# A change to a kernel

A Trainium2 kernel in Tile for eight cores. Each change is traced through the code before it is run; then its result is given, and at the end why.

## The inputs

From the reference program:

~~~python
kernel_name = 'mk_prb_d1_jaxref_r8_db2e30'
~~~

The reference program's inputs, by name, type and shape, before any split over the cores:

~~~text
L0_attn_x: bfloat16 [32, 256, 128]
L0_attn_ln1_g: bfloat16 [128]
L0_attn_ln1_b: bfloat16 [128]
L0_attn_ln2_g: bfloat16 [128]
L0_attn_ln2_b: bfloat16 [128]
L0_attn_rms_in_w: bfloat16 [128]
L0_attn_Wq: bfloat16 [128, 128]
L0_attn_Wk: bfloat16 [128, 128]
L0_attn_Wv: bfloat16 [128, 256]
L0_attn_conv_q_w: bfloat16 [128, 4]
L0_attn_conv_k_w: bfloat16 [128, 4]
L0_attn_conv_v_w: bfloat16 [256, 4]
L0_attn_Wa: bfloat16 [128, 4]
L0_attn_dt_bias: bfloat16 [4]
L0_attn_A_log: bfloat16 [4]
L0_attn_Wb: bfloat16 [128, 4]
L0_attn_Wg: bfloat16 [128, 256]
L0_attn_o_norm_w: bfloat16 [64]
L0_attn_Wo: bfloat16 [256, 128]
L0_attn_W2: bfloat16 [128, 128]
L0_attn_b2: bfloat16 [128]
L0_ffn_shared_up: bfloat16 [2, 64, 128]
L0_ffn_shared_down: bfloat16 [2, 128, 64]
L0_ffn_routed_up: bfloat16 [16, 64, 128]
L0_ffn_routed_down: bfloat16 [16, 128, 64]
L0_ffn_router_w: bfloat16 [16, 128]
~~~

## The kernel

This version passes the check below. Parts that the changes do not touch are left out, as marked.

~~~python
import numpy as np
import ml_dtypes
import concourse.bass as bass
import concourse.tile as tile
from concourse import mybir
from concourse.replica_groups import get_cc_xor_peer_info
BF = mybir.dt.bfloat16
F32 = mybir.dt.float32
I32 = mybir.dt.int32
ALU = mybir.AluOpType
ACT = mybir.ActivationFunctionType
AX = mybir.AxisListType
PSUM = bass.MemoryType.PSUM
DRAM = bass.MemoryType.DRAM
LEVELS = (1, 2, 4, 8, 16, 32)
def input_shard_spec():
    return {"L0_attn_x": (("core_a", "core_b", "hbm"), None, None)}
def _consts():
    p = np.arange(128)
    q = np.arange(128)
    parts = {}
    parts["ident"] = np.eye(128)
    same = (p[:, None] // 64) == (q[None, :] // 64)
    parts["msj"] = same & (p[:, None] > q[None, :])
    parts["mcum"] = same & (p[:, None] <= q[None, :])
    i64 = np.arange(64)
    parts["mle"] = (p[:, None] % 64) <= i64[None, :]
    parts["neg"] = np.where(same & (q[None, :] >= p[:, None]), 0.0, -30000.0)
    parts["i64"] = (p[:, None] % 64) == i64[None, :]
    parts["i32"] = (p[:, None] % 32) == np.arange(32)[None, :]
    parts["chunk"] = (p[:, None] // 64) == np.arange(2)[None, :]
    lv = []
    for m in LEVELS:
        blk = np.arange(32) // m
        i = p % 64
        ok = ((i[:, None] // (2 * m)) == blk[None, :]) & ((i[:, None] % (2 * m)) >= m)
        diag = i[:, None] == (blk * 2 * m + np.arange(32) % m)[None, :]
        lv.append(np.where(ok, -1.0, 0.0) + diag)
    parts["lmask"] = np.concatenate(lv, 1)
    offs, cols, o = {}, [], 0
# ... lines 41 to 45 left out
def kernel(tc, ins, outs):
    import contextlib
    nc = tc.nc
    V, S, G, T, SY = nc.vector, nc.scalar, nc.gpsimd, nc.tensor, nc.sync
    carr, coff = _consts()
    cdram = nc.inline_tensor(carr, name="own_consts")
    low = np.tile((15 - np.arange(16)).astype(np.int32)[None, :], (128, 1))
    ldram = nc.inline_tensor(low, name="own_low")
    edram = nc.inline_tensor(np.tile(np.eye(128), (1, 8)).astype(ml_dtypes.bfloat16), name="own_eye")
    I = {k[3:]: v for k, v in ins.items()}
    NT = 8
    HV = (0, 1)
    es = contextlib.ExitStack()
    with es:
        cp = es.enter_context(tc.tile_pool(name="cp", bufs=1))
        dr = es.enter_context(tc.tile_pool(name="dr", bufs=1, space=DRAM))
        pp = [es.enter_context(tc.tile_pool(name="pp%d" % f, bufs=2, space=PSUM)) for f in HV]
        px = [es.enter_context(tc.tile_pool(name="px%d" % f, bufs=1, space=PSUM)) for f in HV]
        pf = es.enter_context(tc.tile_pool(name="pf", bufs=2, space=PSUM))
        def sb(shape, dt=BF, name=None, tag=None):
            return cp.tile(shape, dt, name=name, tag=tag or name)
        def two(shape, dt=BF, name=None):
            return [sb(shape, dt, name=name + str(f)) for f in HV]
        def dps(f, dt=F32, n=512):
            return pp[f].tile([128, n], dt, name="dps%d" % f, tag="dps%d" % f)
        def xps(f):
            return px[f].tile([128, 512], F32, name="xps%d" % f, tag="xps%d" % f)
        def fps(dt=F32, n=512):
            return pf.tile([128, n], dt, name="fps", tag="fps")
        def rsqrt(v, y, tmp, out=None):
            V.tensor_scalar(y.bitcast(I32), v.bitcast(I32), 1, None, ALU.logical_shift_right)
            V.tensor_scalar(y.bitcast(I32), y.bitcast(I32), -1.0, float(0x5F3759DF), ALU.mult, ALU.add)
            for it in range(2):
                V.tensor_tensor(tmp, y, y, ALU.mult)
                V.scalar_tensor_tensor(tmp, tmp, -0.5, v, ALU.mult, ALU.mult)
                V.scalar_tensor_tensor(y if out is None or it == 0 else out, tmp, 1.5, y, ALU.add, ALU.mult)
# ... lines 82 to 89 left out
        S.dma_start(out=cst[:], in_=cdram[:, :])
        C = {k: cst[:, o:o + n] for k, (o, n) in coff.items()}
        ident = C["ident"]
        def row_bcast(src, n, name, eng, dt=BF):
            t = sb([128, n], dt, name=name)
            eng.dma_start(out=t[:], in_=src[:].unsqueeze(0).to_broadcast([128, n]))
            return t
        g4 = sb([128, 4, 128], name="g4")
        SY.dma_start(out=g4[:], in_=I["attn_ln1_g"][:].unsqueeze(0).unsqueeze(0).to_broadcast([128, 4, 128]))
        b4 = sb([128, 4, 128], name="b4")
        S.dma_start(out=b4[:], in_=I["attn_ln1_b"][:].unsqueeze(0).unsqueeze(0).to_broadcast([128, 4, 128]))
        wqkv = sb([128, 512], name="wqkv")
        cw = sb([128, 512, 4], name="cw")
        rmsw = sb([128, 1], name="rmsw")
        SY.dma_start(out=rmsw[:], in_=I["attn_rms_in_w"][:].unsqueeze(1))
# ... lines 105 to 110 left out
        SY.dma_start(out=wgab[:, 256:260], in_=I["attn_Wa"][:, :])
        SY.dma_start(out=wgab[:, 260:264], in_=I["attn_Wb"][:, :])
        dtb = row_bcast(I["attn_dt_bias"], 4, "dtb", SY)
        alog = row_bcast(I["attn_A_log"], 4, "alog", SY)
        SY.dma_start(out=wgab[:, 0:256], in_=I["attn_Wg"][:, :])
        rw = sb([16, 128], name="rw")
        SY.dma_start(out=rw[:], in_=I["ffn_router_w"][:, :])
        lowc = sb([128, 16], I32, name="lowc")
        SY.dma_start(out=lowc[:], in_=ldram[:, :])
        upn = sb([128, 9, 128], name="upn")
        SY.dma_start(out=upn[:, 0, :], in_=I["ffn_shared_up"][:, :, :].rearrange("s e h -> (s e) h"))
        SY.dma_start(out=upn[:, 1:9, :], in_=I["ffn_routed_up"][:, :, :].rearrange("(a b) e h -> (b e) a h", b=2))
        dnn = sb([128, 18, 64], name="dnn")
        SY.dma_start(out=dnn[:, 0:2, :], in_=I["ffn_shared_down"][:, :, :].rearrange("s h e -> h s e"))
        SY.dma_start(out=dnn[:, 2:18, :], in_=I["ffn_routed_down"][:, :, :].rearrange("s h e -> h s e"))
        TT = [two([128, 2, 4, 128], name="TT%d_" % h) for h in range(4)]
        XB = [[two([128, 4, 128], name="X%d_%d_" % (k, h)) for h in range(4)] for k in range(2)]
        eye4 = edram[:, 0:512].rearrange("p (a i) -> p a i", a=4)
        for k in range(3):
            for f in HV:
                for h in range(4):
                    SY.dma_start(out=TT[h][f][:, 0] if k == 0 else XB[k - 1][h][f][:], in_=eye4)
        X2 = []
        wo = sb([128, 2, 128], name="wo")
        SY.dma_start(out=wo[:], in_=I["attn_Wo"][:, :].rearrange("(a p) d -> p a d", p=128))
        w2 = sb([128, 128], name="w2")
        SY.dma_start(out=w2[:], in_=I["attn_W2"][:, :])
        onw = sb([128, 1], name="onw")
        SY.dma_start(out=onw[0:64, :], in_=I["attn_o_norm_w"][:].unsqueeze(1))
        SY.dma_start(out=onw[64:128, :], in_=I["attn_o_norm_w"][:].unsqueeze(1))
        g2 = sb([128, 1], name="g2")
        SY.dma_start(out=g2[:], in_=I["attn_ln2_g"][:].unsqueeze(1))
        lb2 = sb([128, 1], name="lb2")
        SY.dma_start(out=lb2[:], in_=I["attn_ln2_b"][:].unsqueeze(1))
        b2 = sb([1, 128], name="b2")
        SY.dma_start(out=b2[:], in_=I["attn_b2"][:].unsqueeze(0))
# ... lines 147 to 162 left out
        wtap = sb([128, 4, 512], name="wtap")
# ... lines 164 to 170 left out
        qkv = two([128, 4, 512], name="qkv")
        gs = two([128, 2, 512], name="gs")
        g_all = sb([128, 8, 4], name="g_bf")
        g_bf = [g_all[:, 0:4, :], g_all[:, 4:8, :]]
# ... lines 175 to 177 left out
        last = [None] * 6
        def htile(n, off=3):
            c = (n % 2) * 128 + off
            return hT[n // 4][:, (n % 4) // 2, c:c + 128]
        def norms(f):
# ... lines 183 to 213 left out
            if f == 1:
                S.activation(al[:], alog[:], ACT.Exp)
            return mv, s12
        def xnorm(f, mv, s12):
            for n in range(4):
                G.tensor_scalar(xn[f][:, n, :], x[f][:, n, :], mv[:, n, 0:1], s12[:, 0, n:n + 1], ALU.subtract, ALU.mult)
            ps = fps(BF, 512)
            for n in range(4):
                T.transpose(ps[:, n * 128:(n + 1) * 128], xn[f][:, n, :], ident)
            S.activation(xnT[f][:].rearrange("p n t -> p (n t)"), ps[:], ACT.Copy)
        D = [two([128, 512], name="D%d_" % h) for h in range(4)]
        ab = xps(0)
        zs = {k: sb([128, 8, 8], F32, name="z_" + k) for k in ("z", "a", "w", "y", "e", "d")}
        def gates():
            z, za, w1, y0, ey, dn = (zs[k] for k in ("z", "a", "w", "y", "e", "d"))
            for n in range(8):
                T.matmul(ab[:, n * 8:(n + 1) * 8], htile(n), wgab[:, 256:264], start=True, stop=True)
            V.tensor_tensor(z[:], ab[:, 0:64].rearrange("p (n k) -> p n k", n=8), dtb8[:].unsqueeze(1).to_broadcast([128, 8, 8]), ALU.add)
            V.scalar_tensor_tensor(za[:], z[:], -1.0, z[:], ALU.mult, ALU.max)
            S.activation(za[:], za[:], ACT.Exp, scale=-1.0)
            V.tensor_scalar(w1[:], za[:], 2.0, None, ALU.add)
            V.reciprocal(w1[:], w1[:])
            V.scalar_tensor_tensor(y0[:], za[:], 2.0, w1[:], ALU.mult, ALU.mult)
            e = S.activation(ey[:], y0[:], ACT.Exp)
            V.scalar_tensor_tensor(dn[:], za[:], 1.0, ey[:], ALU.add, ALU.add)
            V.scalar_tensor_tensor(ey[:], za[:], 1.0, ey[:], ALU.add, ALU.subtract)
            V.reciprocal(dn[:], dn[:])
            V.scalar_tensor_tensor(ey[:], ey[:], 2.0, dn[:], ALU.mult, ALU.mult)
            V.scalar_tensor_tensor(ey[:], za[:], 0.02, ey[:], ALU.is_ge, ALU.mult)
            V.tensor_tensor(y0[:], y0[:], ey[:], ALU.add)
            V.scalar_tensor_tensor(z[:], z[:], 0.0, y0[:], ALU.max, ALU.add)
            V.scalar_tensor_tensor(g_all[:], z[:, :, 0:4], -1.0, al[:].unsqueeze(1).to_broadcast([128, 8, 4]), ALU.mult, ALU.mult)
            return e
        def sums(f):
            gflat = g_bf[f].rearrange("p n h -> p (n h)")
            cg = dps(f)
            T.matmul(cg[:, 0:16], C["mcum"], gflat, start=True, stop=True)
            T.matmul(cg[:, 16:32], C["msj"], gflat, start=True, stop=True)
            S.activation(eG[f][:, 0:32], cg[:, 0:32], ACT.Exp)
            rhsD = [sb([128, 4, 64], name="rhsD%d_%d" % (h, f)) for h in range(4)]
            for h in range(4):
                (G if h % 2 else V).tensor_tensor(
                    rhsD[h][:], C["mle"].unsqueeze(1).to_broadcast([128, 4, 64]),
                    g_bf[f][:, :, h:h + 1].to_broadcast([128, 4, 64]), ALU.mult)
            return rhsD
        def decay(f, rhsD):
            for h in range(4):
                ps = dps(f)
                T.matmul(ps[:], C["msj"], rhsD[h][:].unsqueeze(2).to_broadcast([128, 4, 2, 64]), start=True, stop=False)
                T.matmul(ps[:], ident, C["neg"].unsqueeze(1).to_broadcast([128, 4, 128]), start=False, stop=True)
                S.activation(D[h][f][:], ps[:], ACT.Exp)
        ediag = two([128, 8, 32], F32, name="ediag")
        gexp = two([128, 16, 32], name="gexp")
        def chunk_prep(f):
            G.tensor_copy(gexp[f][:], g_bf[f].rearrange("p n h -> p (n h)").unsqueeze(2).to_broadcast([128, 16, 32]))
        def chunk_decay(f):
            cg = dps(f)
            for n in range(4):
                T.matmul(cg[:, 2 * n:2 + 2 * n], gexp[f][:, 4 * n:4 * n + 4, :].rearrange("p h k -> p (h k)"), C["chunk"], start=True, stop=True)
            last[1] = S.activation(eG[f][:, 32:40], cg[:, 0:8], ACT.Exp)
            G.tensor_tensor(ediag[f][:], eG[f][:, 32:40].unsqueeze(2).to_broadcast([128, 8, 32]),
                            C["i32"].unsqueeze(1).to_broadcast([128, 8, 32]), ALU.mult)
        def silu2(dst, ps):
            last[3] = S.activation(dst, ps[:], ACT.Silu)
        def project(f):
            for n in range(4):
                ps = dps(f)
                for i in range(4):
                    T.matmul(ps[:], htile(4 * f + n, i), wtap[:, i, :], start=(i == 0), stop=(i == 3))
                silu2(qkv[f][:, n, :], ps)
        th = [sb([128, 512], F32, name="th%d" % k) for k in range(2)]
        def gate_proj(f):
            for a in range(2):
                ps = fps()
                T.matmul(ps[:], wgab[:, a * 128:(a + 1) * 128], hT[f][:, :, 3:259], start=True, stop=True)
                t = th[a]
                S.activation(t[:], ps[:], ACT.Tanh, scale=0.5)
                V.scalar_tensor_tensor(gs[f][:, a, :], t[:], 1.0, ps[:], ALU.add, ALU.mult)
        kn = two([128, 4, 128], name="kn")
        qn = two([128, 4, 128], name="qn")
        qg = two([128, 4, 128], name="qg")
        kT = two([128, 4, 128], name="kT")
        qT_ = two([128, 4, 128], name="qT_")
        R = two([128, 4, 4, 96], name="R")
        PK = two([128, 4, 4, 192], name="PK")
        Lb = [two([128, 4, 128], name="Lb%d_" % h) for h in range(4)]
        def l2(f):
            qsq = sb([128, 4, 256], name="qsq%d" % f, tag="sq%d" % f)
            V.tensor_tensor(qsq[:], qkv[f][:, :, 0:256], qkv[f][:, :, 0:256], ALU.mult)
            ss = sb([128, 4, 8], F32, name="ss%d" % f)
            V.tensor_reduce(ss[:], qsq[:].rearrange("p n (h d) -> p n h d", d=32), axis=AX.X, op=ALU.add)
            V.tensor_scalar(ss[:], ss[:], 1e-6, None, ALU.add)
            rs = sb([128, 4, 8], F32, name="rs%d" % f)
            tr = sb([128, 4, 8], F32, name="tr%d" % f)
            rsqrt(ss[:], rs[:], tr[:])
            cq = sb([128, 4, 4], F32, name="cq%d" % f)
            V.tensor_scalar(cq[:], rs[:, :, 0:4], 32.0 ** -0.5, None, ALU.mult)
            return cq, rs
        def hv(t, a):
            return t[:, :, a:a + 128].rearrange("p n (h d) -> p n h d", d=32)
        def hb(c, d=32):
            return c.unsqueeze(3).to_broadcast([128, 4, 4, d])
        def scale(f, cq, rs):
            eGi = eG[f][:, 0:16].rearrange("p (n h) -> p n h", n=4)
            eGd = eG[f][:, 16:32].rearrange("p (n h) -> p n h", n=4)
            ck = sb([128, 4, 4], F32, name="ck%d" % f)
            V.tensor_tensor(ck[:], rs[:, :, 4:8], sbeta[f], ALU.mult)
            V.tensor_tensor(hv(kn[f], 0), hv(qkv[f], 128), hb(ck[:]), ALU.mult)
            ps = px[f].tile([128, 512], BF, name="kps%d" % f, tag="xps%d" % f)
            for n in range(4):
                T.transpose(ps[:, n * 128:(n + 1) * 128], kn[f][:, n, :], ident)
            last[0] = S.activation(kT[f][:].rearrange("p n t -> p (n t)"), ps[:], ACT.Copy)
            ckd = sb([128, 4, 4], F32, name="ckd%d" % f)
            V.tensor_tensor(ckd[:], ck[:], eGd, ALU.mult)
            ckd2 = sb([128, 2, 4, 4], F32, name="ckd2%d" % f)
            V.tensor_tensor(ckd2[:].rearrange("p c n h -> p c (n h)"),
                            ckd[:].rearrange("p n h -> p (n h)").unsqueeze(1).to_broadcast([128, 2, 16]),
                            C["chunk"].unsqueeze(2).to_broadcast([128, 2, 16]), ALU.mult)
            ckg = sb([128, 4, 4], F32, name="ckg%d" % f)
            V.scalar_tensor_tensor(ckg[:], ck[:], -1.0, eGi, ALU.mult, ALU.mult)
            cqg = sb([128, 4, 4], F32, name="cqg%d" % f)
            V.tensor_tensor(cqg[:], cq[:], eGi, ALU.mult)
            return cqg, ckd2, ckg
        def pool_copies(f, cq, cqg, ckd2, ckg):
            G.tensor_tensor(hv(qn[f], 0), hv(qkv[f], 0), hb(cq[:]), ALU.mult)
            G.tensor_tensor(R[f][:, :, :, 0:32].rearrange("p h n d -> p n h d"), hv(qkv[f], 128), hb(ckg[:]), ALU.mult)
            G.tensor_tensor(R[f][:, :, :, 32:96].rearrange("p h n d -> p n h d"),
                            qkv[f][:, :, 256:512].rearrange("p n (h d) -> p n h d", d=64), hb(sbeta[f], 64), ALU.mult)
            G.tensor_tensor(hv(qg[f], 0), hv(qkv[f], 0), hb(cqg[:]), ALU.mult)
            for c in range(2):
                G.tensor_tensor(PK[f][:, :, :, 128 + 32 * c:160 + 32 * c].rearrange("p h n d -> p n h d"),
                                hv(qkv[f], 128), hb(ckd2[:, c]), ALU.mult)
        def q_transpose(f):
            ps = dps(f, BF, 512)
            for n in range(4):
                T.transpose(ps[:, n * 128:(n + 1) * 128], qn[f][:, n, :], ident)
            S.activation(qT_[f][:].rearrange("p n t -> p (n t)"), ps[:], ACT.Copy)
        def kq(f, h, which):
            r = slice(32 * h, 32 * h + 32)
            ps = dps(f)
            for n in range(4):
                T.matmul(ps[:, n * 128:(n + 1) * 128], kT[f][r, n, :], (qT_ if which else kT)[f][r, n, :],
                         start=(n == 0), stop=True, skip_group_check=True, tile_position=(32 * h, 0))
            dst = PK[f][:, h, :, 0:128] if which else Lb[h][f][:]
            V.tensor_tensor(dst, ps[:].rearrange("p (n i) -> p n i", n=4),
                            D[h][f][:].rearrange("p (n i) -> p n i", n=4), ALU.mult)
            if not which:
                last[4 + f] = G.affine_select(out=dst, in_=dst, pattern=[[0, 4], [-1, 128]], compare_op=ALU.not_equal, fill=1.0, base=0, channel_multiplier=1)
        gB = sb([128, 8, 1024], name="gB")
        def router():
            ps = fps()
            rps = fps(BF, 1024)
            T.transpose(rps[:, 0:16], rw[:], ident[0:16, 0:16])
            rwT = sb([128, 16], name="rwT")
            V.tensor_copy(rwT[:], rps[:, 0:16])
            for n in range(NT):
                T.matmul(ps[:, n * 16:(n + 1) * 16], xnT[n // 4][:, n % 4, :], rwT[:], start=True, stop=True)
            lg = ps[:, 0:128].rearrange("p (n r) -> p n r", n=NT)
            mx = sb([128, NT], F32, name="mx")
            V.tensor_reduce(mx[:], lg, axis=AX.X, op=ALU.max)
            ee = sb([128, NT, 16], F32, name="ee")
            V.tensor_tensor(ee[:], lg, mx[:].unsqueeze(2).to_broadcast([128, NT, 16]), ALU.subtract)
            last[2] = S.activation(ee[:], ee[:], ACT.Exp)
            es_ = sb([128, NT], F32, name="es")
            V.tensor_reduce(es_[:], ee[:], axis=AX.X, op=ALU.add)
            V.reciprocal(es_[:], es_[:])
            eu = sb([128, NT, 16], F32, name="eu")
            V.tensor_scalar(eu[:].bitcast(I32), ee[:].bitcast(I32), -16, None, ALU.bitwise_and)
            V.tensor_tensor(eu[:].bitcast(I32), eu[:].bitcast(I32), lowc[:].unsqueeze(1).to_broadcast([128, NT, 16]), ALU.bitwise_or)
            m8 = sb([128, NT, 8], F32, name="m8")
            for n in range(NT):
                V.max(m8[:, n, :], eu[:, n, :])
            V.tensor_tensor(eu[:], eu[:], m8[:, :, 3:4].to_broadcast([128, NT, 16]), ALU.is_ge)
            V.tensor_tensor(ee[:], ee[:], eu[:], ALU.mult)
            gt = sb([128, NT, 16], name="gt")
            V.tensor_tensor(gt[:], ee[:], es_[:].unsqueeze(2).to_broadcast([128, NT, 16]), ALU.mult)
            gps = fps(BF, 1024)
            for n in range(NT):
                T.transpose(gps[0:16, n * 128:(n + 1) * 128], gt[:, n, :], ident)
            gT = sb([16, 1024], name="gT")
            V.tensor_copy(gT[:], gps[0:16, :])
            gdr = dr.tile([16, 1024], BF, name="gdr")
            SY.dma_start(out=gdr[:], in_=gT[:])
            gview = gdr[:].rearrange("(a b) t -> b a t", b=2)
            for e in range(2):
                G.dma_start(out=gB[e * 64:(e + 1) * 64, :, :],
                             in_=gview[e].unsqueeze(0).to_broadcast([64, 8, 1024]))
        def cols(t, m, second):
            v = t.rearrange("p n (b s j) -> p (n b) s j", s=2, j=m)
            return v[:, :, 1 if second else 0, :]
        def level(lv, f, h, xp):
            m = LEVELS[lv]
            nb = 32 // m
            lm = C["lmask"][:, lv * 32:(lv + 1) * 32].rearrange("p (b j) -> p b j", j=m)
            end = m == 32
            tt = TT[h][f]
            X = tt[:, 0] if lv == 0 else X2[f][:, 4 * h:4 * h + 4, :] if lv == 3 else XB[lv % 2][h][f][:]
            ps = xp[:, (h % 2) * 256:(h % 2) * 256 + 256]
            for n in range(4):
                src = ident.unsqueeze(1) if lv == 0 else tt[:, 0, n:n + 1, :]
                T.matmul(ps[:, n * 64:(n + 1) * 64], Lb[h][f][:, n, :], cols(src, m, False),
                         start=True, stop=True, skip_group_check=True)
            yield
            xf = cols(X, m, False)
            V.tensor_tensor(xf.rearrange("p (g b) j -> p g b j", b=nb),
                            ps.rearrange("p (g b j) -> p g b j", b=nb, j=m),
                            lm.unsqueeze(1).to_broadcast([128, 8, nb, m]), ALU.mult)
            if lv == 0:
                ps = dps(f, BF, 512)
                for n in range(4):
                    T.transpose(ps[:, n * 128:(n + 1) * 128], X[:, n, :], ident)
                S.activation(tt[:, 1].rearrange("p n i -> p (n i)"), ps[:], ACT.Copy)
                return
            ps = dps(f)
            for n in range(4):
                if not end:
                    T.matmul(ps[:, n * 64:(n + 1) * 64], tt[:, 1, n, :], cols(X[:, n:n + 1, :], m, False),
                             start=True, stop=True, skip_group_check=True)
                T.matmul(ps[:, 256 + n * 64:256 + (n + 1) * 64], X[:, n, :], cols(tt[:, 1, n:n + 1, :], m, True),
                         start=True, stop=True, skip_group_check=True)
            if end:
                S.activation(cols(tt[:, 1], m, True), ps[:, 256:512].rearrange("p (n j) -> p n j", j=m), ACT.Copy)
            else:
                base = tt[:].rearrange("p a n i -> p (a n i)")
                sel = bass.AP(base.tensor, base.offset, [list(base.ap[0]), [512 + m, 2], [2 * m, 8 * nb], [1, m]])
                S.activation(sel, ps[:].rearrange("p (a n j) -> p a n j", a=2, j=m), ACT.Copy)
            if lv in (1, 2):
                SY.dma_start(out=X, in_=eye4)
        def levels():
            for lv in range(6):
                for u in range(2):
                    for f in HV:
                        xp = xps(f)
                        run(level(lv, f, 2 * u, xp), level(lv, f, 2 * u + 1, xp))
                for f in HV:
                    if lv == 1:
                        q_transpose(f)
                    if lv in (2, 3):
                        for h in (2 * lv - 4, 2 * lv - 3):
                            kq(f, h, 1)
        Z = [sb([128, 4, 512], name="Z%d" % f, tag="qkv%d" % f)[:].rearrange("p a b -> p (a b)")[:, 0:1536].rearrange("p (h n d) -> p h n d", h=4, n=4) for f in HV]
        qT = two([128, 4, 128], name="qT")
        AT = two([128, 4, 2, 32], name="AT")
        Sb = two([128, 2, 3, 64], name="Sb")
        og = two([128, 2, 4, 128], name="og")
        osq = [sb([128, 2, 4, 128], name="osq%d" % f, tag="sq%d" % f) for f in HV]
        x1 = two([128, 4, 128], F32, name="x1")
        mines = two([128, 512], name="mines")
        done = []
        def back(f, n0, K):
            nt, tl = slice(n0, n0 + K), "%d_%d" % (f, n0)
            ns = range(n0, n0 + K)
            nb = K // 2
            hs = 4 // K
            for h0 in range(0, 4, hs):
                ps = dps(f)
                for h in range(h0, h0 + hs):
                    for n in ns:
                        o = ((h - h0) * K + n - n0) * 96
                        T.matmul(ps[:, o:o + 96], TT[h][f][:, 1, n, :], R[f][:, h, n, :],
                                 start=(o == 0), stop=True, skip_group_check=True)
                S.activation(Z[f][:, h0:h0 + hs, nt, :].rearrange("p h n d -> p h (n d)"),
                             ps[:, 0:384].rearrange("p (h d) -> p h d", h=hs), ACT.Copy)
            yield
            pB = xps(f)
            first = True
            for c, cn in ((0, ns), (1, ns[::2])):
                for k, n in enumerate(cn):
                    o = c * 64 * K + k * 64
                    for h in range(4):
                        T.matmul(pB[32 * h:32 * h + 32, o:o + 64], PK[f][:, h, n, 128 + 32 * c:160 + 32 * c], Z[f][:, h, n, 32:96],
                                 start=first, stop=True, skip_group_check=True, tile_position=(0, 32 * h))
                    first = False
            for m0 in range(n0, n0 + K, 2):
                ps = dps(f)
                for k in range(2):
                    n = m0 + k
                    T.matmul(ps[:, k * 192:k * 192 + 128], qg[f][:, n, :], ident, start=(k == 0), stop=False, skip_group_check=True)
                    for h in range(4):
                        T.matmul(ps[32 * h:32 * h + 32, k * 192:(k + 1) * 192], Z[f][:, h, n, 0:32], PK[f][:, h, n, :],
                                 start=False, stop=True, skip_group_check=True, tile_position=(0, 32 * h))
                pv = ps[:, 0:384].rearrange("p (n d) -> p n d", d=192)
                V.tensor_tensor(AT[f][:, m0:m0 + 2].rearrange("p n c d -> p n (c d)"), pv[:, :, 128:192],
                                ediag[f][:, 2 * m0:2 * m0 + 4, :].rearrange("p (n c) d -> p n (c d)", c=2), ALU.add)
                S.activation(qT[f][:, m0:m0 + 2, :], pv[:, :, 0:128], ACT.Copy)
            yield
            b0 = n0 // 2
            bs = slice(b0, b0 + nb)
            B0 = pB[:, 0:64 * K].rearrange("p (b s v) -> p b s v", s=2, v=64)
            B1 = pB[:, 64 * K:64 * K + 64 * nb].rearrange("p (b v) -> p b v", v=64)
            V.tensor_copy(Sb[f][:, bs, 0, :], B0[:, :, 0, :])
            for j, dst in ((1, B1), (2, B0[:, :, 1, :])):
                for b in range(nb):
                    for h in range(4):
                        r = slice(32 * h, 32 * h + 32)
                        n = n0 + 2 * b
                        a = AT[f][r, n, 1, :] if j == 1 else AT[f][r, n + 1, 0, :]
                        T.matmul(dst[r, b, :], a, Sb[f][r, b0 + b, j - 1, :], start=False, stop=True,
                                 skip_group_check=True, tile_position=(32 * h, 32 * h))
                V.tensor_copy(Sb[f][:, bs, j, :], dst)
                yield
            for hh in range(2):
                ps = dps(f)
                for k in range(2):
                    h = 2 * hh + k
                    for n in ns:
                        o = (n - n0) * 128
                        T.matmul(ps[64 * k:64 * k + 64, o:o + 128], Z[f][:, h, n, 32:96], PK[f][:, h, n, 0:128],
                                 start=(n == n0), stop=False, skip_group_check=True, tile_position=(0, 64 * k))
                for j in (1, 2, 3):
                    for b in range(nb):
                        for k in range(2):
                            h = 2 * hh + k
                            r = slice(32 * h, 32 * h + 32)
                            n, c = n0 + 2 * b + j // 2, j % 2
                            o = (n - n0) * 128 + c * 64
                            T.matmul(ps[64 * k:64 * k + 64, o:o + 64], Sb[f][r, b0 + b, j - 1, :],
                                     qT[f][r, n, c * 64:c * 64 + 64], start=False, stop=True, skip_group_check=True,
# ... lines 532 to 561 left out
            W = 128 * K
# ... lines 563 to 624 left out
        def ffn_up(f):
            with tc.issue_after(last[1].ins):
                for a in range(9):
                    ps = fps()
                    T.matmul(ps[:], upT[:, a, :], xnT[f][:].rearrange("p n t -> p (n t)"), start=True, stop=True)
                    S.activation(act[f][:, a, :], ps[:], ACT.Gelu)
                    if a > 0:
                        (V if f and a % 2 else G).tensor_tensor(act[f][:, a, :], act[f][:, a, :], gB[:, a - 1, f * 512:(f + 1) * 512], ALU.mult)
        def ffn_down(f):
            ps = fps()
            T.matmul(ps[:], ident, x[f][:].rearrange("p n d -> p (n d)"), start=True, stop=False, skip_group_check=True)
            for n in range(4):
                for a in range(9):
                    T.matmul(ps[:, n * 128:(n + 1) * 128], act[f][:, a, n * 128:(n + 1) * 128], dnT[:, a, :],
                             start=False, stop=(a == 8), skip_group_check=True)
            S.activation(xs[f][:], ps[:], ACT.Copy)
        def run(*gens):
            gens = list(gens)
            while gens:
                for g in list(gens):
                    try:
                        next(g)
                    except StopIteration:
                        gens.remove(g)
        nm = [norms(f) for f in HV]
        ey_exp = gates()
        for f in HV:
            xnorm(f, *nm[f])
        router()
        with tc.issue_after(ey_exp.ins), tc.issue_after(last[2].ins):
            for f in HV:
                project(f)
        for f in HV:
            X2.append(sb([128, 16, 128], name="X2%d" % f, tag=("cw", "wtap")[f]))
            for k in range(2):
                SY.dma_start(out=X2[f][:, 8 * k:8 * k + 8, :], in_=edram[:, :].rearrange("p (a i) -> p a i", a=8))
        recv = dr.tile([8, 8, 128, 128], BF, name="recv")
        for f in HV:
            chunk_prep(f)
        with tc.issue_after(last[3].ins):
            S.activation(sb_all[:], zs["z"][:, :, 4:8], ACT.Exp, scale=-0.5)
            nr, sc = [], []
            for f in HV:
                nr.append(l2(f))
            for f in HV:
                rd = sums(f)
                sc.append(scale(f, *nr[f]))
                decay(f, rd)
                for h in range(4):
                    kq(f, h, 0)
                chunk_decay(f)
            for f in HV:
                with tc.issue_after(last[5].ins):
                    pool_copies(f, nr[f][0], *sc[f])
        with tc.issue_after(last[0].ins):
            ffn_weights()
            for f in HV:
                gate_proj(f)
        levels()
# ... lines 684 to 695 left out
        parts = [(f, n0) for f in HV for n0 in (0, 2)]
        with tc.collective(replica_groups=[list(range(8))], shared_outs=[recv[:]], sems=4) as cc:
            for k, (f, n0) in enumerate(parts):
                for arm in tc.SwitchCoreId([mybir.EngineType.Pool]):
                    rank = arm.logical % 8
                    def route(r):
                        return get_cc_xor_peer_info(arm.logical - rank + r, r, node_id_4=arm.node_id_4)
# ... lines 703 to 707 left out
                    else:
                        if k == 0:
                            cc.wait_entry_barrier(synchronizes=[recv[:]])
                        got = sum(bin(route(r).peer_dma_mask).count("1") for r in range(1, 8))
                        cc.wait_inc(cc.sems[k], 2 * got, acquire=[recv[:, 4 * f + n0:4 * f + n0 + 2]])
        orow = outs[0][:, :, :].flatten_outer_dims().rearrange("(r n p) d -> r n (p d)", r=8, p=128)
        with tc.If(pid == 0):
# ... lines 715 to 720 left out
~~~

## The check

Each version is built for the chip and then run in the instruction-level simulator with its race detector on. The run must end, and the outputs must be finite and agree with the reference within bounds. A version can fail by a data race, a semaphore race, a deadlock, NaN or inf, wrong values, a read of memory that it has not written, or a refusal by the build. The simulator fills memory that was never written with NaN and refuses most reads of bytes that still belong to an earlier tile. Tile gives a tile its slot at its first write; tiles of one tag take their slots in the order in which the code first writes them, while other ready work may be reordered; a deadlock over slots is found when the kernel is built. The race detector takes semaphore waits and drains, with what follows from them, as order. Queue order serves between TensorE's matmuls and transposes, except in the row-tile case below; on another engine it does not order a compute instruction's write after an earlier compute instruction's read, whatever the distance. It also counts as data races, when nothing orders them, two engines on one PSUM bank and 32-partition quadrant, reads included; two matmuls from different row tiles of one tiling mode into one bank and quadrant; and two Pool instructions in which different Q7 cores both read or both write the same 16 partitions, the cores being counted from each operand's start partition. A wait on an engine's compute instruction covers its earlier compute instructions. Most reads of SBUF or PSUM bytes last written under another tensor's name are refused, padding included.

## Change 1, to the kernel above

~~~diff
--- before.py
+++ after.py
@@ -25,7 +25,9 @@
     parts["mcum"] = same & (p[:, None] <= q[None, :])
     i64 = np.arange(64)
     parts["mle"] = (p[:, None] % 64) <= i64[None, :]
-    parts["neg"] = np.where(same & (q[None, :] >= p[:, None]), 0.0, -30000.0)
+    parts["neg"] = np.where(i64[None, :] >= p[:, None] % 64, 0.0, -30000.0)
+    step = (i64[None, :] % 2 == 1) & (p[:, None] % 64 + 1 == i64[None, :])
+    parts["pair"] = np.where(step, -1.0, 0.0) + ((p[:, None] % 64) == i64[None, :])
     parts["i64"] = (p[:, None] % 64) == i64[None, :]
     parts["i32"] = (p[:, None] % 32) == np.arange(32)[None, :]
     parts["chunk"] = (p[:, None] // 64) == np.arange(2)[None, :]
@@ -51,7 +53,7 @@
     cdram = nc.inline_tensor(carr, name="own_consts")
     low = np.tile((15 - np.arange(16)).astype(np.int32)[None, :], (128, 1))
     ldram = nc.inline_tensor(low, name="own_low")
-    edram = nc.inline_tensor(np.tile(np.eye(128), (1, 8)).astype(ml_dtypes.bfloat16), name="own_eye")
+    edram = nc.inline_tensor(np.tile(np.eye(64), (2, 8)).astype(ml_dtypes.bfloat16), name="own_eye")
     I = {k[3:]: v for k, v in ins.items()}
     NT = 8
     HV = (0, 1)
@@ -123,14 +125,13 @@
         dnn = sb([128, 18, 64], name="dnn")
         SY.dma_start(out=dnn[:, 0:2, :], in_=I["ffn_shared_down"][:, :, :].rearrange("s h e -> h s e"))
         SY.dma_start(out=dnn[:, 2:18, :], in_=I["ffn_routed_down"][:, :, :].rearrange("s h e -> h s e"))
-        TT = [two([128, 2, 4, 128], name="TT%d_" % h) for h in range(4)]
-        XB = [[two([128, 4, 128], name="X%d_%d_" % (k, h)) for h in range(4)] for k in range(2)]
-        eye4 = edram[:, 0:512].rearrange("p (a i) -> p a i", a=4)
-        for k in range(3):
-            for f in HV:
-                for h in range(4):
-                    SY.dma_start(out=TT[h][f][:, 0] if k == 0 else XB[k - 1][h][f][:], in_=eye4)
-        X2 = []
+        TU = [two([128, 2, 2, 4, 64], name="TU%d_" % u) for u in range(2)]
+        XL = [[two([128, 2, 4, 64], name="X%d_%d_" % (lv, u)) for u in range(2)] for lv in range(5)]
+        eye8 = edram[:, :].rearrange("p (h n i) -> p h n i", h=2, n=4)
+        for lv in range(-1, 5):
+            for u in range(2):
+                for f in HV:
+                    SY.dma_start(out=TU[u][f][:, 0] if lv < 0 else XL[lv][u][f][:], in_=eye8)
         wo = sb([128, 2, 128], name="wo")
         SY.dma_start(out=wo[:], in_=I["attn_Wo"][:, :].rearrange("(a p) d -> p a d", p=128))
         w2 = sb([128, 128], name="w2")
@@ -221,7 +222,7 @@
             for n in range(4):
                 T.transpose(ps[:, n * 128:(n + 1) * 128], xn[f][:, n, :], ident)
             S.activation(xnT[f][:].rearrange("p n t -> p (n t)"), ps[:], ACT.Copy)
-        D = [two([128, 512], name="D%d_" % h) for h in range(4)]
+        D = [two([128, 512], name="D%d_" % u) for u in range(2)]
         ab = xps(0)
         zs = {k: sb([128, 8, 8], F32, name="z_" + k) for k in ("z", "a", "w", "y", "e", "d")}
         def gates():
@@ -250,18 +251,20 @@
             T.matmul(cg[:, 0:16], C["mcum"], gflat, start=True, stop=True)
             T.matmul(cg[:, 16:32], C["msj"], gflat, start=True, stop=True)
             S.activation(eG[f][:, 0:32], cg[:, 0:32], ACT.Exp)
-            rhsD = [sb([128, 4, 64], name="rhsD%d_%d" % (h, f)) for h in range(4)]
-            for h in range(4):
-                (G if h % 2 else V).tensor_tensor(
-                    rhsD[h][:], C["mle"].unsqueeze(1).to_broadcast([128, 4, 64]),
-                    g_bf[f][:, :, h:h + 1].to_broadcast([128, 4, 64]), ALU.mult)
+            rhsD = [sb([128, 2, 4, 64], name="rhsD%d_%d" % (u, f)) for u in range(2)]
+            for u in range(2):
+                for k in range(2):
+                    h = 2 * u + k
+                    (G if k else V).tensor_tensor(
+                        rhsD[u][:, k], C["mle"].unsqueeze(1).to_broadcast([128, 4, 64]),
+                        g_bf[f][:, :, h:h + 1].to_broadcast([128, 4, 64]), ALU.mult)
             return rhsD
         def decay(f, rhsD):
-            for h in range(4):
+            for u in range(2):
                 ps = dps(f)
-                T.matmul(ps[:], C["msj"], rhsD[h][:].unsqueeze(2).to_broadcast([128, 4, 2, 64]), start=True, stop=False)
-                T.matmul(ps[:], ident, C["neg"].unsqueeze(1).to_broadcast([128, 4, 128]), start=False, stop=True)
-                S.activation(D[h][f][:], ps[:], ACT.Exp)
+                T.matmul(ps[:], C["msj"], rhsD[u][:].rearrange("p h n i -> p (h n i)"), start=True, stop=False)
+                T.matmul(ps[:], ident, C["neg"].unsqueeze(1).to_broadcast([128, 8, 64]), start=False, stop=True)
+                S.activation(D[u][f][:], ps[:], ACT.Exp)
         ediag = two([128, 8, 32], F32, name="ediag")
         gexp = two([128, 16, 32], name="gexp")
         def chunk_prep(f):
@@ -296,7 +299,9 @@
         qT_ = two([128, 4, 128], name="qT_")
         R = two([128, 4, 4, 96], name="R")
         PK = two([128, 4, 4, 192], name="PK")
-        Lb = [two([128, 4, 128], name="Lb%d_" % h) for h in range(4)]
+        for f in HV:
+            V.memset(PK[f][:].rearrange("p h n d -> p (h n d)").bitcast(F32), 0.0)
+        Lb = [two([128, 2, 4, 64], name="Lb%d_" % u) for u in range(2)]
         def l2(f):
             qsq = sb([128, 4, 256], name="qsq%d" % f, tag="sq%d" % f)
             V.tensor_tensor(qsq[:], qkv[f][:, :, 0:256], qkv[f][:, :, 0:256], ALU.mult)
@@ -309,6 +314,7 @@
             cq = sb([128, 4, 4], F32, name="cq%d" % f)
             V.tensor_scalar(cq[:], rs[:, :, 0:4], 32.0 ** -0.5, None, ALU.mult)
             return cq, rs
+        CH = (slice(0, 64), slice(64, 128))
         def hv(t, a):
             return t[:, :, a:a + 128].rearrange("p n (h d) -> p n h d", d=32)
         def hb(c, d=32):
@@ -348,17 +354,25 @@
             for n in range(4):
                 T.transpose(ps[:, n * 128:(n + 1) * 128], qn[f][:, n, :], ident)
             S.activation(qT_[f][:].rearrange("p n t -> p (n t)"), ps[:], ACT.Copy)
-        def kq(f, h, which):
-            r = slice(32 * h, 32 * h + 32)
-            ps = dps(f)
-            for n in range(4):
-                T.matmul(ps[:, n * 128:(n + 1) * 128], kT[f][r, n, :], (qT_ if which else kT)[f][r, n, :],
-                         start=(n == 0), stop=True, skip_group_check=True, tile_position=(32 * h, 0))
-            dst = PK[f][:, h, :, 0:128] if which else Lb[h][f][:]
-            V.tensor_tensor(dst, ps[:].rearrange("p (n i) -> p n i", n=4),
-                            D[h][f][:].rearrange("p (n i) -> p n i", n=4), ALU.mult)
+        def kq(f, u, which):
+            for k in range(2):
+                h = 2 * u + k
+                r = slice(32 * h, 32 * h + 32)
+                ps = dps(f)
+                for n in range(4):
+                    for c in range(2):
+                        cc = slice(64 * c, 64 * c + 64)
+                        T.matmul(ps[cc, 64 * n:64 * n + 64], kT[f][r, n, cc], (qT_ if which else kT)[f][r, n, cc],
+                                 start=True, stop=True, skip_group_check=True, tile_position=(32 * h, 64 * c))
+                for c in CH if which else (slice(0, 128),):
+                    dst = PK[f][c, h, :, c.start:c.start + 64] if which else Lb[u][f][:, k]
+                    V.tensor_tensor(dst, ps[c, 0:256].rearrange("p (n i) -> p n i", n=4),
+                                    D[u][f][c, 256 * k:256 * k + 256].rearrange("p (n i) -> p n i", n=4), ALU.mult)
             if not which:
-                last[4 + f] = G.affine_select(out=dst, in_=dst, pattern=[[0, 4], [-1, 128]], compare_op=ALU.not_equal, fill=1.0, base=0, channel_multiplier=1)
+                for c in range(2):
+                    d = Lb[u][f][64 * c:64 * c + 64].rearrange("p h n i -> p (h n) i")
+                    last[4 + f] = G.affine_select(out=d, in_=d, pattern=[[0, 8], [-1, 64]], compare_op=ALU.not_equal,
+                                                  fill=1.0, base=0, channel_multiplier=1)
         gB = sb([128, 8, 1024], name="gB")
         def router():
             ps = fps()
@@ -399,58 +413,56 @@
                 G.dma_start(out=gB[e * 64:(e + 1) * 64, :, :],
                              in_=gview[e].unsqueeze(0).to_broadcast([64, 8, 1024]))
         def cols(t, m, second):
-            v = t.rearrange("p n (b s j) -> p (n b) s j", s=2, j=m)
+            v = t.rearrange("p h n (b s j) -> p (h n b) s j", s=2, j=m)
             return v[:, :, 1 if second else 0, :]
-        def level(lv, f, h, xp):
+        def ncols(t, m, second):
+            return t.rearrange("p (b s j) -> p b s j", s=2, j=m)[:, :, 1 if second else 0, :]
+        def tri(ps, o, w, lhs, rhs):
+            for k in range(2):
+                for n in range(4):
+                    q = o + (k * 4 + n) * w
+                    for c in range(2):
+                        T.matmul(ps[CH[c], q:q + w], lhs(CH[c], k, n), rhs(CH[c], k, n), start=True, stop=True,
+                                 skip_group_check=True, tile_position=(64 * c, 64 * c))
+        def level(lv, f, u, xp):
             m = LEVELS[lv]
             nb = 32 // m
-            lm = C["lmask"][:, lv * 32:(lv + 1) * 32].rearrange("p (b j) -> p b j", j=m)
+            lm = C["lmask"][:, lv * 32:(lv + 1) * 32]
             end = m == 32
-            tt = TT[h][f]
-            X = tt[:, 0] if lv == 0 else X2[f][:, 4 * h:4 * h + 4, :] if lv == 3 else XB[lv % 2][h][f][:]
-            ps = xp[:, (h % 2) * 256:(h % 2) * 256 + 256]
-            for n in range(4):
-                src = ident.unsqueeze(1) if lv == 0 else tt[:, 0, n:n + 1, :]
-                T.matmul(ps[:, n * 64:(n + 1) * 64], Lb[h][f][:, n, :], cols(src, m, False),
-                         start=True, stop=True, skip_group_check=True)
-            yield
+            tt, L = TU[u][f], Lb[u][f]
+            X = tt[:, 0] if lv == 0 else XL[lv - 1][u][f][:]
+            ps = xp[:, u * 256:u * 256 + 256]
+            tri(ps, 0, 32, lambda c, k, n: L[c, k, n, :],
+                lambda c, k, n: ncols(C["i64"][c] if lv == 0 else tt[c, 0, k, n, :], m, False))
             xf = cols(X, m, False)
             V.tensor_tensor(xf.rearrange("p (g b) j -> p g b j", b=nb),
                             ps.rearrange("p (g b j) -> p g b j", b=nb, j=m),
-                            lm.unsqueeze(1).to_broadcast([128, 8, nb, m]), ALU.mult)
+                            lm.rearrange("p (b j) -> p b j", j=m).unsqueeze(1).to_broadcast([128, 8, nb, m]), ALU.mult)
             if lv == 0:
-                ps = dps(f, BF, 512)
-                for n in range(4):
-                    T.transpose(ps[:, n * 128:(n + 1) * 128], X[:, n, :], ident)
-                S.activation(tt[:, 1].rearrange("p n i -> p (n i)"), ps[:], ACT.Copy)
+                V.tensor_tensor(tt[:, 1].rearrange("p h n i -> p (h n) i"), L[:].rearrange("p h n i -> p (h n) i"),
+                                C["pair"].unsqueeze(1).to_broadcast([128, 8, 64]), ALU.mult)
                 return
             ps = dps(f)
-            for n in range(4):
-                if not end:
-                    T.matmul(ps[:, n * 64:(n + 1) * 64], tt[:, 1, n, :], cols(X[:, n:n + 1, :], m, False),
-                             start=True, stop=True, skip_group_check=True)
-                T.matmul(ps[:, 256 + n * 64:256 + (n + 1) * 64], X[:, n, :], cols(tt[:, 1, n:n + 1, :], m, True),
-                         start=True, stop=True, skip_group_check=True)
+            if not end:
+                tri(ps, 0, 32, lambda c, k, n: tt[c, 1, k, n, :], lambda c, k, n: ncols(X[c, k, n, :], m, False))
+            tri(ps, 256, 32, lambda c, k, n: X[c, k, n, :], lambda c, k, n: ncols(tt[c, 1, k, n, :], m, True))
             if end:
                 S.activation(cols(tt[:, 1], m, True), ps[:, 256:512].rearrange("p (n j) -> p n j", j=m), ACT.Copy)
             else:
-                base = tt[:].rearrange("p a n i -> p (a n i)")
+                base = tt[:].rearrange("p a h n i -> p (a h n i)")
                 sel = bass.AP(base.tensor, base.offset, [list(base.ap[0]), [512 + m, 2], [2 * m, 8 * nb], [1, m]])
                 S.activation(sel, ps[:].rearrange("p (a n j) -> p a n j", a=2, j=m), ACT.Copy)
-            if lv in (1, 2):
-                SY.dma_start(out=X, in_=eye4)
         def levels():
+            xp = [xps(f) for f in HV]
             for lv in range(6):
                 for u in range(2):
                     for f in HV:
-                        xp = xps(f)
-                        run(level(lv, f, 2 * u, xp), level(lv, f, 2 * u + 1, xp))
+                        level(lv, f, u, xp[f])
                 for f in HV:
                     if lv == 1:
                         q_transpose(f)
                     if lv in (2, 3):
-                        for h in (2 * lv - 4, 2 * lv - 3):
-                            kq(f, h, 1)
+                        kq(f, lv - 2, 1)
         Z = [sb([128, 4, 512], name="Z%d" % f, tag="qkv%d" % f)[:].rearrange("p a b -> p (a b)")[:, 0:1536].rearrange("p (h n d) -> p h n d", h=4, n=4) for f in HV]
         qT = two([128, 4, 128], name="qT")
         AT = two([128, 4, 2, 32], name="AT")
@@ -470,8 +482,9 @@
                 for h in range(h0, h0 + hs):
                     for n in ns:
                         o = ((h - h0) * K + n - n0) * 96
-                        T.matmul(ps[:, o:o + 96], TT[h][f][:, 1, n, :], R[f][:, h, n, :],
-                                 start=(o == 0), stop=True, skip_group_check=True)
+                        for c in range(2):
+                            T.matmul(ps[CH[c], o:o + 96], TU[h // 2][f][CH[c], 1, h % 2, n, :], R[f][CH[c], h, n, :],
+                                     start=True, stop=True, skip_group_check=True, tile_position=(64 * c, 64 * c))
                 S.activation(Z[f][:, h0:h0 + hs, nt, :].rearrange("p h n d -> p h (n d)"),
                              ps[:, 0:384].rearrange("p (h d) -> p h d", h=hs), ACT.Copy)
             yield
@@ -654,10 +667,6 @@
         with tc.issue_after(ey_exp.ins), tc.issue_after(last[2].ins):
             for f in HV:
                 project(f)
-        for f in HV:
-            X2.append(sb([128, 16, 128], name="X2%d" % f, tag=("cw", "wtap")[f]))
-            for k in range(2):
-                SY.dma_start(out=X2[f][:, 8 * k:8 * k + 8, :], in_=edram[:, :].rearrange("p (a i) -> p a i", a=8))
         recv = dr.tile([8, 8, 128, 128], BF, name="recv")
         for f in HV:
             chunk_prep(f)
@@ -670,8 +679,8 @@
                 rd = sums(f)
                 sc.append(scale(f, *nr[f]))
                 decay(f, rd)
-                for h in range(4):
-                    kq(f, h, 0)
+                for u in range(2):
+                    kq(f, u, 0)
                 chunk_decay(f)
             for f in HV:
                 with tc.issue_after(last[5].ins):
~~~

### Trace

1. The diff in order.
   - Constants: `neg` shrinks from 128 to 64 columns, and `pair` (64 columns) is new.
   - `edram` becomes [128, 512].
   - `TT`/`XB`/`X2` give way to `TU` (4 tiles [128,2,2,4,64]) and `XL` (20 tiles [128,2,4,64]), filled through `eye8`.
   - `D` and `Lb` go from 8 tiles to 4, and `rhsD` packs two heads.
   - `PK` gets a Vector memset.
   - `kq` takes a head pair and splits by chunk.
   - `level` uses 64x64 tiles through `tri`, and lv 0 replaces a transpose by `pair`.
   - `levels` takes one `xps` tile per f.
   - `back` splits the Z matmul by chunk.
   - The `X2` block and its reuse of tags `cw`/`wtap` go.

2. Constants. The width changes by -64 + 64 = 0, so the hidden offset code and the size of `cst` see the same total. `step` is true at odd i with p%64+1 == i. Thus `pair` is +1 on the diagonal, -1 at (2b, 2b+1), and 0 elsewhere, per 64-row chunk. All values of `pair` are exact in bf16.

3. Space. TT+XB was 16+16 KiB per partition; TU is 4 x 2 KiB and XL is 20 x 1 KiB, 28 KiB in all. D and Lb each fall by 4 KiB. rhsD is unchanged. The sum shrinks.

4. Eye fill. `np.tile(np.eye(64), (2, 8))` is [128, 512]; `eye8` is [128,2,4,64]. `lv=-1` writes `TU[u][f][:, 0]`, and lv 0..4 write `XL[lv]`, 24 DMAs in all. `level` reads `XL[lv - 1]` for lv 1..5, indices 0..4. Every X is therefore written in full, and each serves only one level, which is why the refill DMA `if lv in (1, 2)` can go. The printed lines have no other use of `eye4` or `X2`.

5. Decay. `msj` keeps only p > q in the same chunk, and rhsD[p,h,n,i] is g where p%64 <= i. Out[q,(h n i)] is the sum over the chunk of q, so no second copy of i is needed. `neg` broadcast to [128,8,64] adds -30000 where i < p%64. Width 2·4·64 = 512 fp32, one bank. Exp gives D finite, with zeros below. V writes rhsD k=0 and G writes k=1, in disjoint columns, both before the matmul; Tile adds the waits.

6. `kq`, which=0, u=0, k=0: h=0, r=0:32; n=0,c=0 writes ps[0:64, 0:64]; c=1 writes ps[64:128, 0:64]. At n=3 the columns are 192:256. Is each `start=True` harmful? The Trainium skill's PSUM page says it clears bits, not data, and nothing accumulates here, so earlier columns keep their values. All eight matmuls share row tile 32h; the next head takes another `dps` tile, whose reuse waits for the V reader. For u=1, k=1: h=3, D columns 256:512, `Lb[1][f][:, 1]`. V reads one PSUM and one SBUF input, which is legal.

7. The diagonal. `affine_select` runs on Lb[0:64] and Lb[64:128] with pattern [[0,8],[-1,64]], `base=0`, `channel_multiplier=1`. If the channel counts from the operand's start, p - i is zero on each chunk's diagonal. If it counted absolute partitions, the c=1 half would keep its raw diagonal and T would be wrong. The Trainium skill does not say which for this instruction. The check counts Pool's cores from each operand's start partition, which fits the relative reading but does not prove it. It stays a residual risk.

8. Pool overlap. With c=1, cores 0-3 serve partitions 64-127 of Lb, while c=0 writes partitions 0-63. The two share no partitions, so between them different cores never meet.

9. `kq`, which=1. c=0 writes PK[0:64, h, :, 0:64], and c=1 writes PK[64:128, h, :, 64:128]. Who writes the cross blocks that `back` reads in `PK[f][:, h, n, 0:128]`? The memset: 4·4·192 = 3072 bf16, even, viewed as 1536 F32. It is traced at definition, ahead of `pool_copies` and `kq`, so Tile's tracked WAW order keeps the zeros first. The old values there were exp(-30000) = 0 times a product, the same result.

10. `level` at lv 0, m=1, nb=32. `tri` runs q=(k·4+n)·32, at most 224+32=256, inside u·256. lhsT L[c,k,n,:] is [64,64]; rhs is the even columns of `i64`, [64,32,1], for c=1 starting at partition 64 like the weights. V's `(g b j)` view with g=8 matches q order. `lmask` gives diagonal 1 and -L^T at (2b+1, 2b). `tt[:, 1]` must be the transpose: diagonal 1 and -L[2b,2b+1], which is L·`pair` once the diagonal is 1. Both inputs of that V instruction are SBUF at partition 0.

11. Middle level lv=3, m=8, nb=4. L^T·T on first-half columns goes into XL[2]. The first product, lhsT tt1, is T·X in columns 0:256; the second, X^T·tt1, is in 256:512. `sel` has [520,2],[16,32],[1,8]: 32·16 = 512, equal to the a stride 2·4·64, so a=0 lands in the first halves of T and a=1 in the second halves of T^T. Head strides 256 = 4·64 let `(h n b)` merge uniformly.

12. Last level lv=5: only columns 256:512 are written, and ACT reads only these; tt0 is not needed afterwards. No unwritten PSUM is read.

13. Bank safety in `tri`. c=0 is row tile 0 into quadrants 0-1; c=1 is row tile 64 into quadrants 2-3. Different row tiles never share bank and quadrant. Does V reading xp for u=0 collide with TensorE writing u=1 in the same bank? Tile serialises same-bank pairs of two engines within one tensor, and here it is one tile. That closes it, at a cost in overlap only.

14. Slots. `px` has bufs=1. For f=0 the tag order is `ab`, `kps0`, `xp[0]`, then two `pB`; for f=1, `kps1`, `xp[1]`, then two `pB`. Up to the first `pB`, each holder's last reader is traced before the next first write, and `levels` ends before `back`; the second `pB` of an f waits for the first one's last reader, which does not depend on it. `dps` tiles are each read before two more are needed. No cycle appears.

15. `back` Z. For each c, every `start=True` clears the bits of its own quadrants, not data, so earlier columns keep their values. TU[h // 2], h % 2: h=3 gives TU[1], index 1. ACT reads 0:384, four blocks of 96. Row tiles again keep to separate quadrants. The remainder of `back` is partly left out and sees Z, PK and R in unchanged layouts.

16. Weighing. The algebra, indices, banks and first writes close. The riskiest new access is `affine_select` on Lb[64:128] with base 0, settled only under the start-relative channel reading, which the check's wording supports; next is the cross block of PK, closed by the memset. The forecast is a pass, with wrong values from the diagonal as the main alternative.

Verdict before the run: it passes the check (chance of passing: 77 in 100).

### Result

The version passed the check.

## Why change 1 passed

A near version failed with a data race:

~~~text
concourse.bass_interp.WorkerRaceCondition: Worker process crashed during simulation: 1 (exit code 1), 2 (exit code 1), 3 (exit code 1), 4 (exit code 1), 5 (exit code 1), 6 (exit code 1), 7 (exit code 1), 8 (exit code 1)
[cut]
~~~

From that version to this one (the hunks that bear on the fault; 2 others are left out):

~~~diff
--- before.py
+++ after.py
@@ -299,5 +299,7 @@
         qT_ = two([128, 4, 128], name="qT_")
         R = two([128, 4, 4, 96], name="R")
-        PK = two([128, 4, 4, 96], name="PK")
+        PK = two([128, 4, 4, 192], name="PK")
+        for f in HV:
+            V.memset(PK[f][:].rearrange("p h n d -> p (h n d)").bitcast(F32), 0.0)
         Lb = [two([128, 2, 4, 64], name="Lb%d_" % u) for u in range(2)]
         def l2(f):
@@ -329,10 +332,14 @@
             ckd = sb([128, 4, 4], F32, name="ckd%d" % f)
             V.tensor_tensor(ckd[:], ck[:], eGd, ALU.mult)
+            ckd2 = sb([128, 2, 4, 4], F32, name="ckd2%d" % f)
+            V.tensor_tensor(ckd2[:].rearrange("p c n h -> p c (n h)"),
+                            ckd[:].rearrange("p n h -> p (n h)").unsqueeze(1).to_broadcast([128, 2, 16]),
+                            C["chunk"].unsqueeze(2).to_broadcast([128, 2, 16]), ALU.mult)
             ckg = sb([128, 4, 4], F32, name="ckg%d" % f)
             V.scalar_tensor_tensor(ckg[:], ck[:], -1.0, eGi, ALU.mult, ALU.mult)
             cqg = sb([128, 4, 4], F32, name="cqg%d" % f)
             V.tensor_tensor(cqg[:], cq[:], eGi, ALU.mult)
-            return cqg, ckd, ckg
-        def pool_copies(f, cq, cqg, ckd, ckg):
+            return cqg, ckd2, ckg
+        def pool_copies(f, cq, cqg, ckd2, ckg):
             G.tensor_tensor(hv(qn[f], 0), hv(qkv[f], 0), hb(cq[:]), ALU.mult)
             G.tensor_tensor(R[f][:, :, :, 0:32].rearrange("p h n d -> p n h d"), hv(qkv[f], 128), hb(ckg[:]), ALU.mult)
@@ -340,5 +347,7 @@
                             qkv[f][:, :, 256:512].rearrange("p n (h d) -> p n h d", d=64), hb(sbeta[f], 64), ALU.mult)
             G.tensor_tensor(hv(qg[f], 0), hv(qkv[f], 0), hb(cqg[:]), ALU.mult)
-            G.tensor_tensor(PK[f][:, :, :, 64:96].rearrange("p h n d -> p n h d"), hv(qkv[f], 128), hb(ckd[:]), ALU.mult)
+            for c in range(2):
+                G.tensor_tensor(PK[f][:, :, :, 128 + 32 * c:160 + 32 * c].rearrange("p h n d -> p n h d"),
+                                hv(qkv[f], 128), hb(ckd2[:, c]), ALU.mult)
         def q_transpose(f):
             ps = dps(f, BF, 512)
@@ -347,16 +356,17 @@
             S.activation(qT_[f][:].rearrange("p n t -> p (n t)"), ps[:], ACT.Copy)
         def kq(f, u, which):
-            ps = dps(f)
             for k in range(2):
-                r = slice(64 * u + 32 * k, 64 * u + 32 * k + 32)
+                h = 2 * u + k
+                r = slice(32 * h, 32 * h + 32)
+                ps = dps(f)
                 for n in range(4):
-                    o = (k * 4 + n) * 64
                     for c in range(2):
                         cc = slice(64 * c, 64 * c + 64)
-                        T.matmul(ps[cc, o:o + 64], kT[f][r, n, cc], (qT_ if which else kT)[f][r, n, cc],
-                                 start=True, stop=True, skip_group_check=True, tile_position=(64 * u + 32 * k, 64 * c))
-            dst = PK[f][:, 2 * u:2 * u + 2, :, 0:64] if which else Lb[u][f][:]
-            V.tensor_tensor(dst, ps[:].rearrange("p (h n i) -> p h n i", h=2, n=4),
-                            D[u][f][:].rearrange("p (h n i) -> p h n i", h=2, n=4), ALU.mult)
+                        T.matmul(ps[cc, 64 * n:64 * n + 64], kT[f][r, n, cc], (qT_ if which else kT)[f][r, n, cc],
+                                 start=True, stop=True, skip_group_check=True, tile_position=(32 * h, 64 * c))
+                for c in CH if which else (slice(0, 128),):
+                    dst = PK[f][c, h, :, c.start:c.start + 64] if which else Lb[u][f][:, k]
+                    V.tensor_tensor(dst, ps[c, 0:256].rearrange("p (n i) -> p n i", n=4),
+                                    D[u][f][c, 256 * k:256 * k + 256].rearrange("p (n i) -> p n i", n=4), ALU.mult)
             if not which:
                 for c in range(2):
@@ -486,6 +495,6 @@
                     o = c * 64 * K + k * 64
                     for h in range(4):
-                        T.matmul(pB[32 * h:32 * h + 32, o:o + 64], PK[f][CH[c], h, n, 64:96], Z[f][CH[c], h, n, 32:96],
-                                 start=first, stop=True, skip_group_check=True, tile_position=(64 * c, 32 * h))
+                        T.matmul(pB[32 * h:32 * h + 32, o:o + 64], PK[f][:, h, n, 128 + 32 * c:160 + 32 * c], Z[f][:, h, n, 32:96],
+                                 start=first, stop=True, skip_group_check=True, tile_position=(0, 32 * h))
                     first = False
             for m0 in range(n0, n0 + K, 2):
@@ -493,17 +502,12 @@
                 for k in range(2):
                     n = m0 + k
-                    T.matmul(ps[:, k * 192:(k + 1) * 192].rearrange("p (c d) -> p c d", c=2)[:, :, 0:64], qg[f][:, n, :],
-                             ident.rearrange("p (c i) -> p c i", c=2), start=(k == 0), stop=False, skip_group_check=True)
-                for k in range(2):
-                    n = m0 + k
+                    T.matmul(ps[:, k * 192:k * 192 + 128], qg[f][:, n, :], ident, start=(k == 0), stop=False, skip_group_check=True)
                     for h in range(4):
-                        for c in range(2):
-                            o = k * 192 + c * 96
-                            T.matmul(ps[32 * h:32 * h + 32, o:o + 96], Z[f][CH[c], h, n, 0:32], PK[f][CH[c], h, n, :],
-                                     start=False, stop=True, skip_group_check=True, tile_position=(64 * c, 32 * h))
-                pv = ps[:, 0:384].rearrange("p (n d) -> p n d", d=96)
-                V.tensor_tensor(AT[f][:, m0:m0 + 2].rearrange("p n c d -> p (n c) d"), pv[:, :, 64:96],
-                                ediag[f][:, 2 * m0:2 * m0 + 4, :], ALU.add)
-                S.activation(qT[f][:, m0:m0 + 2, :].rearrange("p n (c i) -> p (n c) i", c=2), pv[:, :, 0:64], ACT.Copy)
+                        T.matmul(ps[32 * h:32 * h + 32, k * 192:(k + 1) * 192], Z[f][:, h, n, 0:32], PK[f][:, h, n, :],
+                                 start=False, stop=True, skip_group_check=True, tile_position=(0, 32 * h))
+                pv = ps[:, 0:384].rearrange("p (n d) -> p n d", d=192)
+                V.tensor_tensor(AT[f][:, m0:m0 + 2].rearrange("p n c d -> p n (c d)"), pv[:, :, 128:192],
+                                ediag[f][:, 2 * m0:2 * m0 + 4, :].rearrange("p (n c) d -> p n (c d)", c=2), ALU.add)
+                S.activation(qT[f][:, m0:m0 + 2, :], pv[:, :, 0:128], ACT.Copy)
             yield
             b0 = n0 // 2
@@ -528,8 +532,6 @@
                     for n in ns:
                         o = (n - n0) * 128
-                        for c in range(2):
-                            T.matmul(ps[64 * k:64 * k + 64, o + 64 * c:o + 64 * c + 64], Z[f][CH[c], h, n, 32:96],
-                                     PK[f][CH[c], h, n, 0:64], start=(n == n0 and c == 0), stop=False,
-                                     skip_group_check=True, tile_position=(64 * c, 64 * k))
+                        T.matmul(ps[64 * k:64 * k + 64, o:o + 128], Z[f][:, h, n, 32:96], PK[f][:, h, n, 0:128],
+                                 start=(n == n0), stop=False, skip_group_check=True, tile_position=(0, 64 * k))
                 for j in (1, 2, 3):
                     for b in range(nb):
~~~

The deciding rule is stated with the check and on the Trainium skill's PSUM page: two matmuls from different row tiles of one tiling mode must not write one PSUM bank and quadrant when nothing orders them, and queue order does not help.

The place where this kernel could break is `kq`. Head h takes contraction rows `slice(32 * h, 32 * h + 32)`, so its row tile changes with h, while both heads of a pair write the same quadrants for a given chunk. Inside the loop over k, `ps = dps(f)` gives each head its own tile, so all eight matmuls into it share row tile 32h. A reused slot waits for its reader.

The near version took `ps` once, ahead of that loop. Row tiles `64 * u` and `64 * u + 32` then met in one bank and quadrant. In `back` it also used `tile_position=(64 * c, 32 * h)` and `(64 * c, 64 * k)`, which put row tiles 0 and 64 there. The passing version contracts all 128 rows at `(0, 32 * h)` and `(0, 64 * k)`, with `PK` zero in the cross-chunk blocks and `ckd2` masked by chunk.

The message is cut and names no pair. The `kq` pair is likely first, being issued earliest; each site alone was not run.

`tri` and the Z product keep row tiles 0 and 64 because each writes only `CH[c]`, separate quadrants.

On a chip. No chip run of this version is shown, and a pass in the simulator leaves that open.

The trace in hindsight. The forecast was right. Steps 6, 13 and 15 decided it: one row tile per `dps` tile in `kq`, separate quadrants in `tri`, and the Z product split the same way. Recounted, the 28 KiB for `TU` and `XL`, the 24 fills, the `sel` strides and the 3072 `PK` elements hold. Step 7 left open how `affine_select` counts its channel; the pass settles the start-relative reading for the simulator only. Step 16 ranked that doubt highest, whereas the near run points to row tiles. Steps 14 and 15 rest partly on left-out lines of `back`.

To carry over. When matmuls are split by contraction rows or heads are packed into one PSUM tile, list row tile, bank and quadrant for each matmul. Two different row tiles of one mode must never meet in one bank and quadrant when nothing orders them.
